# A change to a kernel

A Trainium2 kernel in raw Bass. Each change is traced through the code before it is run; then its result is given, and at the end why.

## The inputs

From the reference program:

~~~python
kernel_name = 'mk_sandwich_d1_jaxref_r8_91a45b'
~~~

The reference program's inputs, by name, type and shape:

~~~text
L0_attn_hidden_states: float32 [4, 512, 512]
L0_attn_q_codes: int32 [512, 4096]
L0_attn_q_scales: float32 [4, 4096]
L0_attn_k_codes: int32 [512, 1024]
L0_attn_k_scales: float32 [4, 1024]
L0_attn_v_codes: int32 [512, 1024]
L0_attn_v_scales: float32 [4, 1024]
L0_attn_o_codes: int32 [4096, 512]
L0_attn_o_scales: float32 [32, 512]
L0_ffn_gate_w: int32 [1376, 512]
L0_ffn_gate_s: float32 [1376]
L0_ffn_up_w: int32 [1376, 512]
L0_ffn_up_s: float32 [1376]
L0_ffn_down_w: int32 [512, 1376]
L0_ffn_down_s: float32 [512]
~~~

## The kernel

This version passes the check below. Parts that the changes do not touch are left out, as marked.

~~~python
import math
from contextlib import ExitStack
import concourse.bass as bass
from concourse import mybir
F32 = mybir.dt.float32
F16 = mybir.dt.float16
I32 = mybir.dt.int32
BF16 = mybir.dt.bfloat16
ALU = mybir.AluOpType
ACT = mybir.ActivationFunctionType
AX = mybir.AxisListType.X
P = 128
NB, S, D = 4, 512, 512
NH, NKV, HD = 32, 8, 128
GS = 128
HG = NH // NKV
KT = D // P
TT = S // P
NT = NB * TT
UNITS = NKV * NB
QW, KW = HG * HD, HD
GW = QW + 2 * KW
DFF = 1376
FT = -(-DFF // P)
FLAST = DFF - (FT - 1) * P
CHUNKS = GW // P
CROWS = NKV * CHUNKS
EXACT = 0
TINY = 1e-30
EPS = 1e-5
X_UP = 16.0
W_UP = 1024.0
P_UP = 4096.0
O_UP = 16.0
H_DOWN = 1.0 / 16.0
QK_UP = 16.0
SCORE_SCALE = float(HD) ** -0.5 / (QK_UP * QK_UP)
MASKED = 2.0 ** 30
NO_MINIMUM = 3.0e38
EXP_UP = math.log(P_UP)
GROUPS = ((3,), (2,), (1, 0))
ORDER = (3, 2, 1, 0)
NG = len(GROUPS)
DONE = (1, 2, 4)
S_AT = {3: (0, 0), 2: (1, 0), 1: (2, 0), 0: (2, 256)}
P_AT = {3: 0, 2: 512, 1: 896, 0: 1152}
PW = 1280
BLOCKS = PW // P
RING = 4
FULL = (("K", "Q0"), ("Q1",), ("Q2", "V"), ("Q3",))
LAST = (("Y0",), ("Y1",), ("Y2", "X0"), ("Y3", "X1"))
START = ("K", "Q0", "Q1", "Q2", "V", "Q3")
ROPED = tuple(piece for piece in START if piece != "V")
def slot_sequence(pieces):
    return pieces[:1] + ("O0", "O1", "O2") + pieces[1:] + ("O3",)
def sequence(slots):
    return tuple(x for pieces in slots for x in slot_sequence(pieces))
ENTRIES = len(sequence(FULL))
def place(slots, h, name):
    return sum(len(slot_sequence(p)) for p in slots[:h]) + slot_sequence(slots[h]).index(name)
def bank_of(U_parity, e):
    return (ENTRIES * U_parity + e) % RING
def pieces_before(U):
    return len(START) * (U + 1)
def outs_before(U):
    return HG * KT * U - 3 * KT
def made(U, r, h, slots):
    return [(U + 1, 1 - r, piece, bank_of(r, place(slots, h, piece)), pieces_before(U) + START.index(piece) + 1)
            for piece in slots[h] if piece[0] in "KVQ"]
def made_before(U, r, h, slots):
    return made(U, r, h - 1, slots) if h else made(U - 1, 1 - r, HG - 1, FULL)
def made_two_before(U, r, h, slots):
    return made(U, r, h - 2, slots) if h > 1 else made(U - 1, 1 - r, HG - 2 + h, FULL)
def rope_index(V, piece):
    return len(ROPED) * V + ROPED.index(piece)
ROPE_BUF = {"K": 0, "Q0": 1, "Q1": 2, "Q2": 0, "Q3": 2}
BUF_USERS = {buf: tuple(piece for piece in ROPED if ROPE_BUF[piece] == buf) for buf in range(3)}
def swaps_landed(V, piece):
    users = BUF_USERS[ROPE_BUF[piece]]
    return 32 * (len(users) * V + users.index(piece) + 1)
def buffer_before(V, piece):
    users = BUF_USERS[ROPE_BUF[piece]]
    at = users.index(piece)
    return rope_index(V, users[at - 1]) + 1 if at else rope_index(V - 1, users[-1]) + 1
def after(eng, sem, value):
    if isinstance(value, int) and value <= 0:
        return
    eng.wait_ge(sem, value)
def flat(ap):
    return ap.rearrange("p a w -> p (a w)")
def layer(nc, x, w_codes, w_scales, o_codes, o_scales,
          gate_t, gate_s, up_t, up_s, down_t, down_s, cos_t, sin_t, ident_in, mask_in,
          head_scales, keep_in, scratch, out):
    ctx = ExitStack()
    with ctx:
        def sem(name):
            return ctx.enter_context(nc.semaphore(name))
        def psum(name, shape):
            return ctx.enter_context(nc.psum_tensor(name, shape, F32))
        def sb(name, shape, dt, where=ctx):
            return where.enter_context(nc.sbuf_tensor(name, shape, dt))
        ps_s = psum("ps_s", [P, 3, 512])
        ps_o = psum("ps_o", [P, 512])
        ps_p = psum("ps_p", [P, RING, 512])
        gu_bank = [ps_s[:, 0, :], ps_s[:, 1, :], ps_s[:, 2, :], ps_o[:, :]]
        row_bank = [ps_p[:, 2, :], ps_p[:, 3, :], ps_o[:, :]]
        turn_bank = [ps_p[:, 2, :], ps_p[:, 3, :]]
        y = sb("y", [P, NB, KT, S], F32)
        x_hi = sb("x_hi", [P, KT, NB * S], F16)
        x_lo = sb("x_lo", [P, KT, NB * S], F16)
        ffn_w = sb("ffn_w", [P, 2 * KT * DFF + FT * D], F16)
        gate_w = ffn_w[:, 0:KT * DFF].rearrange("p (k f) -> p k f", k=KT)
        up_w = ffn_w[:, KT * DFF:2 * KT * DFF].rearrange("p (k f) -> p k f", k=KT)
        down_w = ffn_w[:, 2 * KT * DFF:].rearrange("p (k d) -> p k d", k=FT)
        pts = ffn_w[:, 2 * KT * DFF:2 * KT * DFF + 4 * PW].rearrange("p (b k q) -> p b k q", k=BLOCKS, q=P)
        pt_hi, pt_lo = pts[:, 0:2, :, :], pts[:, 2:4, :, :]
        xs = ffn_w[:, 0:2 * NT * D].bitcast(F32).rearrange("p (t d) -> p t d", d=D)
        gate_f = sb("gate_f", [P, FT], F32)
        up_f = sb("up_f", [P, FT], F32)
        ident = sb("ident", [P, P], F32)
        stats = sb("stats", [P, 4, 6], F32)
        mv = sb("mv", [P, 4, 2], F32)
        ve = sb("ve", [P, 4], F32)
        rstd = sb("rstd", [P, 4], F32)
        minus_half = sb("minus_half", [P, 4], F32)
        swap = sb("swap", [P, 3, S], F32)
        rot = sb("rot", [P, 3, S], F32)
        xres, xn = swap, rot
        att = ctx.enter_context(ExitStack())
        w_hi = sb("w_hi", [P, 2 * KT, GW], F16, att)
        w_lo = sb("w_lo", [P, 2 * KT, GW], F16, att)
        wo = sb("wo", [P, 2 * HG, D], F16, att)
        w_code = sb("w_code", [P, 2, GW], I32, att)
        w_scale = sb("w_scale", [P, 2, GW], F32, att)
        o_code = sb("o_code", [P, D], I32, att)
        wo_scale = sb("wo_scale", [P, NH, KT], F32, att)
        k_hi = sb("k_hi", [P, 2, S], F16, att)
        k_lo = sb("k_lo", [P, 2, S], F16, att)
        v_hi = sb("v_hi", [P, 2, S], F16, att)
        v_lo = sb("v_lo", [P, 2, S], F16, att)
        q_hi = sb("q_hi", [P, HG, S], F16, att)
        q_lo = sb("q_lo", [P, HG, S], F16, att)
        other = sb("other", [P, 3, S], F32, att)
        prob = sb("prob", [P, 2, PW], F32, att)
        p_hi = sb("p_hi", [P, PW], F16, att)
# ... lines 146 to 253 left out
        def rows_of(t):
            return y[:, t // TT, :, (t % TT) * P:(t % TT + 1) * P]
        def w_product(n):
            return prob[:, n % 2, 0:GW] if isinstance(n, int) and n < KT else w_scale[:, n % 2, :]
        block = ctx.enter_context(nc.Block())
        @block.sync
        def _(sp):
            def load_x(b):
                sp.dma_start(xs[:, b * TT:(b + 1) * TT, :],
                             x[b].rearrange("(t p) d -> p t d", p=P)).then_inc(x_in[b], 16)
            def load_code(n, buf):
                G, k = (n >> 2) & (NKV - 1), n & (KT - 1)
                sp.dma_start(w_code[:, buf, :],
                             w_codes[bass.ds(G, 1), bass.ds(k * P, P), :].rearrange("a p w -> p (a w)")
                             ).then_inc(w_in[buf], 16)
            def load_scale(n, buf):
                G, k = (n >> 2) & (NKV - 1), n & (KT - 1)
                sp.dma_start(w_scale[:, buf, :],
                             scratch[bass.ds(k, 1), bass.ds(G, 1), :].rearrange("k a w -> (k a) w").to_broadcast([P, GW])
                             ).then_inc(w_in[buf], 16)
            def load_w(n, buf):
                if n < KT + 2:
                    after(sp, w_prod, n - 1)
                else:
                    sp.wait_ge(w_lod, n - 1)
                sp.sem_inc(sp_passed)
                load_code(n, buf)
                load_scale(n, buf)
            def load_o(m):
                after(sp, o_cent, m)
                sp.sem_inc(sp_passed)
                H = m & (NH - 1)
                sp.dma_start(o_code[:, :], o_codes[bass.ds(H * P, P), :]).then_inc(o_in, 16)
            def swap_halves(V, vpar, piece):
                buf = ROPE_BUF[piece]
                after(sp, rot_sum, buffer_before(V, piece))
                sp.sem_inc(sp_passed)
                sp.wait_ge(other_done, rope_index(V, piece) + 1)
                sp.sem_inc(sp_passed)
                sp.dma_start(swap[0:64, buf, :], other[64:128, buf, :]).then_inc(swap_in[buf], 16)
                sp.dma_start(swap[64:128, buf, :], other[0:64, buf, :]).then_inc(swap_in[buf], 16)
            def turn_p_hi(n, hp):
                after(sp, oq_ps, n - 1)
                sp.sem_inc(sp_passed)
                sp.wait_ge(p_hid, n + 1)
                sp.sem_inc(sp_passed)
                sp.dma_start_transpose(pt_hi[:, hp, :, :], p_hi[:, :]).then_inc(pt_hi_in, 16)
            def turn_p_lo(n, hp):
                sp.wait_ge(p_lod, n + 1)
                sp.sem_inc(sp_passed)
                sp.dma_start_transpose(pt_lo[:, hp, :, :], p_lo[:, :]).then_inc(pt_lo_in, 16)
            def turn_o(n, hp):
                after(sp, o_ps, (n - 1) * KT)
                sp.sem_inc(sp_passed)
                sp.wait_ge(oq_lod, n + 1)
                sp.sem_inc(sp_passed)
                sp.dma_start_transpose(ot[:, hp, :, :], flat(o_parts[:, :, :])).then_inc(ot_in, 16)
# ... lines 311 to 342 left out
            def load_res(t):
                after(sp, m_res, t - 1)
                sp.dma_start(xres[:, t % 2, :], x[t // TT, (t % TT) * P:(t % TT + 1) * P, :]).then_inc(res_in[t % 2], 16)
            def unit(U, r, slots=FULL, first=False, more=True, last=False):
                for h in range(HG):
                    n = U * HG + h
                    if first and h == 0:
                        swap_halves(0, 0, "Q3")
                    else:
                        for V, vpar, piece, bank, taken in made_before(U, r, h, slots):
                            if piece != "V":
                                swap_halves(V, vpar, piece)
                    turn_p_hi(n, h % 2)
                    turn_p_lo(n, h % 2)
                    if not (first and h < 2):
                        turn_o(n - 2, h % 2)
                    if first:
                        load_o(h + 1)
                    elif h == 0 and not last:
                        load_o(U + HG)
                    if h == 3 and more:
                        load_w(U + 6, r)
                    if last:
                        if h == 0:
                            sp.wait_ge(rot_sum, len(ROPED) * UNITS)
                        load_res(h)
# ... lines 369 to 388 left out
        def _(pool):
# ... lines 390 to 392 left out
            def rstd_batch(b):
                pool.wait_ge(ln_ve, b + 1)
                pool.tensor_tensor(rstd[:, :], ve[:, :], minus_half[:, :], ALU.pow).then_inc(ln_rstd, 1)
            def rope_add(V, vpar, piece, taken):
                buf = ROPE_BUF[piece]
                pool.wait_ge(piece_dve, taken)
                pool.sem_inc(pool_passed)
                pool.wait_ge(swap_in[buf], swaps_landed(V, piece))
                pool.sem_inc(pool_passed)
                pool.tensor_tensor(rot[:, buf, :], rot[:, buf, :], swap[:, buf, :], ALU.add).then_inc(rot_sum, 1)
            def rope_low(V, vpar, piece):
                buf = ROPE_BUF[piece]
                hi, lo = (k_hi[:, vpar, :], k_lo[:, vpar, :]) if piece == "K" else \
                    (q_hi[:, int(piece[1]), :], q_lo[:, int(piece[1]), :])
                pool.wait_ge(rot_hi, rope_index(V, piece) + 1)
                pool.sem_inc(pool_passed)
                pool.tensor_tensor(lo, rot[:, buf, :], hi, ALU.subtract).then_inc(rot_lo, 1)
            def p_low(n, hp):
                after(pool, pt_lo_in, 16 * n)
                pool.sem_inc(pool_passed)
                pool.wait_ge(p_hid, n + 1)
                pool.sem_inc(pool_passed)
                pool.tensor_tensor(p_lo[:, :], prob[:, hp, :], p_hi[:, :], ALU.subtract).then_inc(p_lod, 1)
            def o_low(n):
                after(pool, ot_in, 16 * n)
                pool.sem_inc(pool_passed)
                pool.wait_ge(oq_hid, n + 1)
                pool.sem_inc(pool_passed)
                pool.tensor_tensor(o_lo, o_f[:, :], o_hi, ALU.subtract).then_inc(oq_lod, 1)
            def dequant(n, buf):
                pool.wait_ge(w_in[buf], 32 * ((n >> 1) + 1))
                pool.sem_inc(pool_passed)
                centred = w_code[:, buf, :].bitcast(F32)
                pool.tensor_scalar(centred, w_code[:, buf, :], -8.0, W_UP, ALU.add, ALU.mult).then_inc(w_centred, 1)
                pool.wait_ge(w_centred, n - KT)
                pool.sem_inc(pool_passed)
                pool.tensor_tensor(w_product(n), centred, w_scale[:, buf, :], ALU.mult).then_inc(w_prod, 1)
            def start_rope(piece):
                rope_add(0, 0, piece, START.index(piece) + 1)
            for b in range(NB):
                pool.memset(y[:, b, :, :], 0.0).then_inc(y_zero, 1)
# ... lines 434 to 445 left out
            def power(q):
                pool.wait_ge(m_ve, q + 1)
                pool.tensor_tensor(rstd[:, q % 4:q % 4 + 1], ve[:, q % 4:q % 4 + 1], minus_half[:, 0:1],
                                   ALU.pow).then_inc(m_rstd, 1)
            def unit(U, r, slots, last=False, first=False):
                for h in range(HG):
                    n = U * HG + h
                    p_low(n, h % 2)
                    if first and h < 2:
                        if h == 1:
                            rope_low(0, 0, "Q3")
                    else:
                        o_low(n - 2)
                        for V, vpar, piece, bank, taken in made_two_before(U, r, h, slots):
                            if piece != "V":
                                rope_low(V, vpar, piece)
                    if first and h == 0:
                        start_rope("Q3")
                    else:
                        for V, vpar, piece, bank, taken in made_before(U, r, h, slots):
                            if piece != "V":
                                rope_add(V, vpar, piece, taken)
                    if h == 1 and not last:
                        dequant(U + 5, 1 - r)
                    if last and h:
                        power(2 * h - 1)
                    if last:
                        power(2 * h)
# ... lines 474 to 494 left out
        def _(act):
            def w_high(n, up=1.0):
                act.wait_ge(w_prod, n + 1)
                act.activation(flat(w_hi[:, bass.ds(n & (2 * KT - 1), 1), :]), w_product(n), ACT.Copy,
                               scale=up).then_inc(w_hid, 1)
            def o_centre(m):
                act.wait_ge(o_in, 16 * (m + 1))
                act.activation(flat(wo[:, bass.ds(m & (2 * HG - 1), 1), :]), o_code[:, :], ACT.Copy,
                               bias=-8.0).then_inc(o_cent, 1)
            def xt_high(b):
                for t in range(b * TT, (b + 1) * TT):
                    act.wait_ge(xt_ps, t + 1)
                    act.activation(x_hi[:, :, t * P:(t + 1) * P],
                                   row_bank[t % 3].rearrange("p (k c) -> p k c", k=KT),
                                   ACT.Copy, scale=X_UP).then_inc(xt_hi, 1)
            def rope_high(V, vpar, piece):
                buf = ROPE_BUF[piece]
                if piece == "K":
                    dst = k_hi[:, vpar, :]
                    after(act, s_ps, (V - 1) * HG * NG)
                else:
                    dst = q_hi[:, int(piece[1]), :]
                    after(act, s_ps, ((V - 1) * HG + int(piece[1]) + 1) * NG)
                act.wait_ge(rot_sum, rope_index(V, piece) + 1)
                act.activation(dst, rot[:, buf, :], ACT.Copy).then_inc(rot_hi, 1)
            def v_high(V, vpar, bank, taken):
                act.wait_ge(piece_ps, taken)
                after(act, oq_ps, (V - 1) * HG)
                act.activation(v_hi[:, vpar, :], ps_p[:, bank, :], ACT.Copy,
                               scale=O_UP / (X_UP * W_UP)).then_inc(v_hid, 1)
            def exps(n, hp, g):
# ... lines 526 to 535 left out
            def p_high(n, hp):
                after(act, pt_hi_in, 16 * n)
                after(act, p_lod, n)
                act.wait_ge(exp_done, (n + 1) * TT)
                act.activation(p_hi[:, :], prob[:, hp, :], ACT.Copy).then_inc(p_hid, 1)
# ... lines 541 to 550 left out
            def rows_out(t, bank):
                act.wait_ge(y_ps, t + 1)
                act.activation(rows_of(t), bank.rearrange("p (k c) -> p k c", k=KT), ACT.Copy).then_inc(y_read, 1)
            def xn_high(t, bank):
                act.wait_ge(m_xt, t + 1)
                act.activation(x_hi[:, :, t * P:(t + 1) * P], bank.rearrange("p (k c) -> p k c", k=KT),
                               ACT.Copy, scale=X_UP).then_inc(m_xhi, 1)
# ... lines 558 to 568 left out
            o_centre(0)
            v_high(0, 0, START.index("V") % 2, START.index("V") + 1)
            rope_high(0, 0, "Q1")
            xt_high(3)
# ... lines 573 to 577 left out
            def ffn_scales():
                act.wait_ge(sc_in, 32)
                act.mul(gate_f[:, :], gate_f[:, :], 1.0 / X_UP).then_inc(sc_cv, 1)
                act.mul(up_f[:, :], up_f[:, :], H_DOWN / X_UP).then_inc(sc_cv, 1)
            def unit(U, r, slots, last=False, first=False):
                for h in range(HG):
                    n = U * HG + h
                    if first and h:
                        o_centre(h)
                    if not (first and h < 2):
                        o_norm(n - 2, (h - 2) % HG)
                    if h == 3 and not last:
                        after(act, o_ps, outs_before(U) + 4)
                        o_centre(U + HG)
                    if h == 2 and not last:
                        act.wait_ge(piece_ps, pieces_before(U))
                        w_high(U + 5)
                    more = not (last and h == HG - 1)
                    if more:
                        exps(n + 1, (h + 1) % 2, 0)
                        exps(n + 1, (h + 1) % 2, 1)
                        exps(n + 1, (h + 1) % 2, 2)
                        p_high(n + 1, (h + 1) % 2)
                    if first and h == 0:
                        rope_high(0, 0, "Q3")
                    else:
                        for V, vpar, piece, bank, taken in made_before(U, r, h, slots):
                            if piece != "V":
                                rope_high(V, vpar, piece)
                    for V, vpar, piece, bank, taken in made(U, r, h, slots):
                        if piece == "V":
                            v_high(V, vpar, bank, taken)
                    for piece in slots[h]:
                        if piece[0] in "XY":
                            (xn_high if piece[0] == "X" else rows_out)(
                                int(piece[1]), ps_p[:, bank_of(r, place(slots, h, piece)), :])
            unit(0, 0, FULL, first=True)
            unit(1, 1, FULL)
# ... lines 616 to 621 left out
            o_norm(UNITS * HG - 1, HG - 1)
            xn_high(TT - 2, ps_p[:, 0, :])
            xn_high(TT - 1, ps_p[:, 1, :])
            act.wait_ge(sc_in, 48)
            act.mul(down_f[:, :], down_f[:, :], 1.0 / H_DOWN).then_inc(sc_cv, 1)
            act.wait_ge(sc_cv, 4)
            def hidden_high(c, f):
                j = c * FT + f
                rows = P if f < FT - 1 else FLAST
                act.wait_ge(hid_done, j + 1)
                after(act, d_ps, c * TT)
                act.activation(h_hi[0:rows, f, :], hid[0:rows, j % 2, :], ACT.Copy).then_inc(h_hid, 1)
# ... lines 634 to 649 left out
        def _(pe):
            pe.wait_ge(const_in, 16)
            def xt(b):
                for t in range(b * TT, (b + 1) * TT):
                    pe.wait_ge(ln_done, t + 1)
                    after(pe, xt_lo, t - 2)
                    for k in range(KT):
                        mm = pe.transpose(row_bank[t % 3][:, k * P:(k + 1) * P], xs[:, t, k * P:(k + 1) * P], ident[:, :])
                    mm.then_inc(xt_ps, 1)
            def by_half(weights):
                return weights.rearrange("p (g k) w -> p g k w", g=2)
            def project(V, batch, piece, bank):
                a = QW if piece == "K" else int(piece[1]) * HD
                half = (V >> 2) & 1
                x0 = batch * S
                for k in range(KT):
                    if isinstance(V, int) and V == 0:
                        pe.wait_ge(w_hid if k == EXACT else w_lod, k + 1)
                    wh, wl = (flat(by_half(part)[:, bass.ds(half, 1), k, a:a + HD]) for part in (w_hi, w_lo))
                    xh, xl = x_hi[:, k, x0:x0 + S], x_lo[:, k, x0:x0 + S]
                    pe.matmul(ps_p[:, bank, :], wh, xh, start=(k == 0), stop=False)
                    mm = pe.matmul(ps_p[:, bank, :], wh, xl, start=False, stop=False)
                    if k != EXACT:
                        mm = pe.matmul(ps_p[:, bank, :], wl, xh, start=False, stop=(k == KT - 1))
                mm.then_inc(piece_ps, 1)
            def project_v(V, batch, bank):
                half = (V >> 2) & 1
                x0 = batch * S
                a = QW + KW
                for k in range(KT):
                    wh, wl = (flat(by_half(part)[:, bass.ds(half, 1), k, a:a + HD]) for part in (w_hi, w_lo))
                    for i in range(TT):
                        o = ps_p[:, bank, i * HD:(i + 1) * HD]
                        xh, xl = (part[:, k, x0 + i * P:x0 + (i + 1) * P] for part in (x_hi, x_lo))
                        pe.matmul(o, xh, wh, start=(k == 0 and i == 0), stop=False)
                        pe.matmul(o, xh, wl, start=False, stop=False)
                        mm = pe.matmul(o, xl, wh, start=False, stop=(k == KT - 1 and i == TT - 1))
                mm.then_inc(piece_ps, 1)
            def output(U, h, hp, nt, bank):
                w = flat(by_half(wo)[:, bass.ds((U >> 2) & 1, 1), h, nt * P:(nt + 1) * P])
                pe.matmul(ps_p[:, bank, :], w, flat(ot[:, hp, 0:TT, :]), start=True, stop=False)
                pe.matmul(ps_p[:, bank, :], w, flat(ot[:, hp, TT:2 * TT, :]), start=False, stop=True).then_inc(o_ps, 1)
            def scores(n, U, upar, h, g):
                if g == 0:
                    pe.wait_ge(rot_lo, rope_index(U, f"Q{h}") + 1)
                    after(pe, low_done, n * TT)
                for i in GROUPS[g]:
                    bank, col = S_AT[i]
                    w = (i + 1) * P
                    o = ps_s[:, bank, col:col + w]
                    qh, ql = q_hi[:, h, i * P:(i + 1) * P], q_lo[:, h, i * P:(i + 1) * P]
                    pe.matmul(o, qh, k_hi[:, upar, 0:w], start=True, stop=False)
                    pe.matmul(o, qh, k_lo[:, upar, 0:w], start=False, stop=False)
                    mm = pe.matmul(o, ql, k_hi[:, upar, 0:w], start=False, stop=True)
                mm.then_inc(s_ps, 1)
            def attend(n, upar, hp, v_taken):
# ... lines 706 to 709 left out
                for i in ORDER:
                    o = ps_o[:, i * P:(i + 1) * P]
                    for j in range(i + 1):
                        vh, vl = v_hi[:, upar, j * HD:(j + 1) * HD], v_lo[:, upar, j * HD:(j + 1) * HD]
                        ph, pl = (part[:, hp, P_AT[i] // P + j, :] for part in (pt_hi, pt_lo))
                        pe.matmul(o, ph, vh, start=(i == ORDER[0] and j == 0), stop=False)
                        pe.matmul(o, ph, vl, start=False, stop=False)
                        mm = pe.matmul(o, pl, vh, start=False, stop=(i == ORDER[-1]))
                mm.then_inc(oq_ps, 1)
            def turn_y(t, bank):
                for k in range(KT):
                    mm = pe.transpose(bank[:, k * P:(k + 1) * P],
                                      y[:, t // TT, k, (t % TT) * P:(t % TT + 1) * P], ident[:, :])
                mm.then_inc(y_ps, 1)
            def turn_xn(t, bank):
                pe.wait_ge(m_xn, t + 1)
                for k in range(KT):
                    mm = pe.transpose(bank[:, k * P:(k + 1) * P], xn[:, t % 2, k * P:(k + 1) * P], ident[:, :])
                mm.then_inc(m_xt, 1)
            def start_piece(j):
                after(pe, piece_dve, j - 1)
                if j == 0:
                    pe.wait_ge(xt_lo, TT)
                (project_v(0, 0, j % 2) if START[j] == "V" else project(0, 0, START[j], j % 2))
            xt(0)
            start_piece(0)
            start_piece(1)
            xt(1)
            start_piece(2)
            start_piece(3)
            xt(2)
            start_piece(4)
            for g in range(NG):
                scores(0, 0, 0, 0, g)
            xt(3)
            start_piece(5)
            def unit(U, b, slots, last=False, first=False):
                r = b % 2
                names = sequence(slots)
                idle = place(slots, 3, "O0") if first else 0
                def bank_free(e):
                    if first and e < RING + idle:
                        skipped = [x for x, name in enumerate(names[:idle]) if name[0] == "O"]
                        used = [x for x in range(e) if x not in skipped and bank_of(r, x) == bank_of(r, e)]
                        pe.wait_ge(piece_dve, len(START) + sum(q[0] in "KVQ" for q in names[:used[-1] + 1]) if used
                                   else len(START))
                        return
                    back = e - RING
                    ahead = names[back] if back >= 0 else sequence(FULL)[back]
                    if back < 0:
                        tail = sequence(FULL)[back + 1:] if back < -1 else ()
                        outs = outs_before(U) - sum(q[0] == "O" for q in tail)
                        pieces = pieces_before(U) - sum(q[0] in "KVQ" for q in tail)
                    else:
                        outs = outs_before(U) + sum(q[0] == "O" for q in names[:back + 1])
                        pieces = pieces_before(U) + sum(q[0] in "KVQ" for q in names[:back + 1])
                    if ahead[0] == "O":
                        after(pe, o_add, outs)
                    elif ahead[0] == "Y":
                        pe.wait_ge(y_read, int(ahead[1]) + 1)
                    elif ahead[0] == "X":
                        pe.wait_ge(m_xlo, int(ahead[1]) + 1)
                    else:
                        pe.wait_ge(piece_dve, pieces)
                def out_tile(n, h, nt):
                    if first and h < 3:
                        return
                    e = place(slots, h, f"O{nt}")
                    bank_free(e)
                    if nt == 0:
                        pe.wait_ge(ot_in, 16 * (n - 2))
                    if h < 3:
                        output(U - 1, h + 1, (h + 1) % 2, nt, bank_of(r, e))
                    else:
                        if first:
                            pe.wait_ge(o_cent, 1)
                        elif b == 0 and nt == 0:
                            pe.wait_ge(o_cent, U + HG)
                        output(U, 0, 0, nt, bank_of(r, e))
                for h in range(HG):
                    n = U * HG + h
                    more = not (last and h == HG - 1)
                    nxt = (n + 1, U, r, h + 1) if h < HG - 1 else (n + 1, U + 1, (r + 1) % 2, 0)
                    if h > 1:
                        attend(n - 2, r, h % 2, pieces_before(U - 1) + START.index("V") + 1)
                    elif not first:
                        attend(n - 2, 1 - r, h % 2, pieces_before(U - 2) + START.index("V") + 1)
                    if more:
                        for g in range(NG):
                            scores(*nxt, g)
                    for entry in slot_sequence(slots[h]):
                        if entry[0] == "O":
                            out_tile(n, h, int(entry[1]))
                            continue
                        e = place(slots, h, entry)
                        if first and h == 0:
                            pe.wait_ge(xt_lo, NT)
                        bank_free(e)
                        bank = ps_p[:, bank_of(r, e), :]
                        if entry[0] == "Y":
                            turn_y(int(entry[1]), bank)
                        elif entry[0] == "X":
                            turn_xn(int(entry[1]), bank)
                        else:
                            if b == NB - 1 and entry == START[0]:
                                pe.wait_ge(w_lod, U + 5)
                            if entry == "V":
                                project_v(U + 1, (b + 1) % NB, bank_of(r, e))
                            else:
                                project(U + 1, (b + 1) % NB, entry, bank_of(r, e))
            unit(0, 0, FULL, first=True)
            unit(1, 1, FULL)
            for U in range(2, UNITS - 1):
                unit(U, U % NB, FULL)
            unit(UNITS - 1, NB - 1, LAST, last=True)
            outs = outs_before(UNITS) + 3 * KT
            def last_output(h, nt, bank):
                if nt == 0:
                    pe.wait_ge(ot_in, 16 * ((UNITS - 1) * HG + h + 1))
                output(UNITS - 1, h, h % 2, nt, bank)
            attend(UNITS * HG - 2, (UNITS - 1) % 2, 0, 0)
            pe.wait_ge(m_xlo, 2)
            pe.wait_ge(y_read, TT)
            pe.wait_ge(o_add, outs - 3 * KT)
            for nt in range(KT):
                last_output(1, nt, nt)
            attend(UNITS * HG - 1, (UNITS - 1) % 2, 1, 0)
            pe.wait_ge(o_add, outs - 3 * KT + 1)
            turn_xn(TT - 2, ps_p[:, 0, :])
            pe.wait_ge(o_add, outs - 3 * KT + 2)
            turn_xn(TT - 1, ps_p[:, 1, :])
            for nt in range(KT):
                pe.wait_ge(o_add, outs - 2 * KT)
                if nt == 2:
                    pe.wait_ge(m_xlo, TT)
                last_output(2, nt, (nt + 2) % RING)
            for nt in range(KT):
                pe.wait_ge(o_add, outs - 2 * KT + nt + 1)
                last_output(3, nt, (nt + 2) % RING)
            pe.wait_ge(oq_norm, UNITS * HG * TT)
            pe.wait_ge(ffn_in, 2 * KT * 16)
            for c in range(NB):
                for f in range(FT):
                    j = c * FT + f
                    rows = P if f < FT - 1 else FLAST
                    if f == 0:
                        pe.wait_ge(m_xlo, (c + 1) * TT)
                    if c + 1 < NB and f in (0, 2, 4, 6):
                        t = (c + 1) * TT + f // 2
                        pe.wait_ge(y_read, t)
                        if t == TT:
                            pe.wait_ge(o_add, outs)
                        turn_y(t, turn_bank[0])
                    if c + 1 < NB and f in (4, 6, 8, 10):
                        t = (c + 1) * TT + (f - 4) // 2
                        pe.wait_ge(m_xlo, t)
                        turn_xn(t, turn_bank[1])
                    after(pe, silu_done, j - 1)
                    after(pe, hid_done, j - 1)
                    for w, bank, done in ((gate_w, 2 * (j % 2), g_ps), (up_w, 2 * (j % 2) + 1, u_ps)):
                        o = gu_bank[bank][0:rows, :]
                        for k in range(KT):
                            wk = w[:, k, f * P:f * P + rows]
                            pe.matmul(o, wk, x_hi[:, k, c * S:(c + 1) * S], start=(k == 0), stop=False)
                            mm = pe.matmul(o, wk, x_lo[:, k, c * S:(c + 1) * S], start=False, stop=(k == KT - 1))
                        mm.then_inc(done, 1)
                for i in range(TT):
                    t = c * TT + i
                    after(pe, z_done, t - 1)
                    if t == 0:
                        pe.wait_ge(down_in, 32)
                    for f in range(FT):
                        rows = P if f < FT - 1 else FLAST
                        w = down_w[0:rows, f, :]
                        if i == 0:
                            pe.wait_ge(h_lod, c * FT + f + 1)
                        pe.matmul(ps_p[:, t % 2, :], h_hi[0:rows, f, i * P:(i + 1) * P], w, start=(f == 0), stop=False)
                        mm = pe.matmul(ps_p[:, t % 2, :], h_lo[0:rows, f, i * P:(i + 1) * P], w,
                                       start=False, stop=(f == FT - 1))
                    mm.then_inc(d_ps, 1)
        @block.vector
        def _(dve):
            def w_low(n, up=1.0, exact=False):
                dve.wait_ge(w_hid, n + 1)
                at = bass.ds(n & (2 * KT - 1), 1)
                a = QW + KW if exact else 0
                dve.scalar_tensor_tensor(flat(w_lo[:, at, a:GW]), w_product(n)[:, a:GW], up, flat(w_hi[:, at, a:GW]),
                                         ALU.mult, ALU.subtract).then_inc(w_lod, 1)
            def exact_rows():
                dve.wait_ge(rows_in, 32)
                dve.tensor_copy(row_round, scale_rows[:, EXACT, :]).then_inc(row_step, 1)
                dve.tensor_scalar(row_sum, scale_rows[:, EXACT, :], TINY, None, ALU.add).then_inc(row_step, 1)
                dve.wait_ge(row_step, 2)
                dve.reciprocal(row_inv, row_sum).then_inc(row_step, 1)
                dve.wait_ge(row_step, 3)
                dve.scalar_tensor_tensor(row_ratio, row_round, TINY, row_inv, ALU.add, ALU.mult).then_inc(row_step, 1)
                dve.wait_ge(row_step, 4)
                dve.tensor_scalar(row_ratio, row_ratio, 1.0, keep[:, 0:1], ALU.subtract, ALU.mult).then_inc(row_step, 1)
                dve.wait_ge(row_step, 5)
                dve.tensor_scalar(row_ratio, row_ratio, 1.0, None, ALU.add).then_inc(row_step, 1)
# ... lines 910 to 923 left out
            def dequant(n, buf):
                dve.wait_ge(w_in[buf], 32 * ((n >> 1) + 1))
                if isinstance(n, int) and n < KT:
                    after(dve, w_lod, n - 1)
                dve.sem_inc(dve_passed)
                dve.scalar_tensor_tensor(w_product(n), w_code[:, buf, :], -8.0, w_scale[:, buf, :],
                                         ALU.add, ALU.mult).then_inc(w_prod, 1)
            def norm_stats(b):
                for i in range(TT):
                    dve.wait_ge(x_in[b], 16) if b else dve.wait_ge(x0_in[i], 16)
                    dve.bn_stats(stats[:, i, :], xs[:, b * TT + i, :]).then_inc(ln_stat, 1)
                for i in range(TT):
                    dve.wait_ge(ln_stat, 2 * TT * b + TT)
                    dve.bn_aggr(mv[:, i, :], stats[:, i, :]).then_inc(ln_stat, 1)
                dve.wait_ge(ln_stat, 2 * TT * (b + 1))
                dve.tensor_scalar(ve[:, :], mv[:, :, 1], EPS, None, ALU.add).then_inc(ln_ve, 1)
            def norm_rows(b):
                dve.wait_ge(ln_rstd, b + 1)
                for i in range(TT):
                    t = b * TT + i
                    dve.tensor_scalar(xs[:, t, :], xs[:, t, :], mv[:, i, 0:1], rstd[:, i:i + 1],
                                      ALU.subtract, ALU.mult).then_inc(ln_done, 1)
            def xt_low(b):
                for t in range(b * TT, (b + 1) * TT):
                    dve.wait_ge(xt_hi, t + 1)
                    dve.scalar_tensor_tensor(x_lo[:, :, t * P:(t + 1) * P],
                                             row_bank[t % 3].rearrange("p (k c) -> p k c", k=KT), X_UP,
                                             x_hi[:, :, t * P:(t + 1) * P], ALU.mult, ALU.subtract).then_inc(xt_lo, 1)
            def take(V, vpar, piece, bank, taken):
                if piece == "V":
                    dve.wait_ge(v_hid, V + 1)
                    dve.sem_inc(dve_passed)
                    dve.scalar_tensor_tensor(v_lo[:, vpar, :], ps_p[:, bank, :], O_UP / (X_UP * W_UP),
                                             v_hi[:, vpar, :], ALU.mult, ALU.subtract).then_inc(piece_dve, 1)
                else:
                    buf = ROPE_BUF[piece]
                    dve.wait_ge(piece_ps, taken)
                    dve.sem_inc(dve_passed)
                    after(dve, swap_in[buf], swaps_landed(V, piece) - 32)
                    dve.sem_inc(dve_passed)
                    G = (V >> 2) & (NKV - 1)
                    f = factor[:, bass.ds(NH + G if piece == "K" else G * HG + int(piece[1]), 1)]
                    dve.scalar_tensor_tensor(other[:, buf, :], ps_p[:, bank, :], f, sin[:, :],
                                             ALU.mult, ALU.mult).then_inc(other_done, 1)
                    after(dve, rot_lo, buffer_before(V, piece))
                    dve.sem_inc(dve_passed)
                    dve.scalar_tensor_tensor(rot[:, buf, :], ps_p[:, bank, :], f, cos[:, :],
                                             ALU.mult, ALU.mult).then_inc(piece_dve, 1)
            def start_piece(j):
                if j == 0:
                    dve.wait_ge(table_in, 64)
                take(0, 0, START[j], j % 2, j + 1)
            def add_output(U, b, h, nt, bank, n):
                dve.wait_ge(o_ps, n + 1)
                tile = y[:, b, nt, :]
                scale = wo_scale[:, bass.ds(((U >> 2) & (NKV - 1)) * HG + h, 1), nt]
                dve.scalar_tensor_tensor(tile, ps_p[:, bank, :], scale, tile, ALU.mult, ALU.add).then_inc(o_add, 1)
            def lows(n, hp, g):
                if g == 0:
                    after(dve, p_lod, n - 1)
                    dve.sem_inc(dve_passed)
                dve.wait_ge(s_ps, n * NG + g + 1)
                dve.sem_inc(dve_passed)
                for i in GROUPS[g]:
                    bank, col = S_AT[i]
                    w = (i + 1) * P
                    dve.tensor_tensor_reduce(prob[:, hp, P_AT[i]:P_AT[i] + w], ps_s[:, bank, col:col + w],
                                             mask[:, S - w:], -SCORE_SCALE, NO_MINIMUM, ALU.add, ALU.min,
                                             accum_out=low[:, hp, i:i + 1]).then_inc(low_done, 1)
            def invert(n, h):
                dve.wait_ge(exp_done, (n + 1) * TT)
                dve.reciprocal(inv_sum[:, h, :], exp_sum[:, h % 2, :]).then_inc(inv_done, 1)
            exact_rows()
            norm_stats(0)
            dequant(0, 0)
            norm_rows(0)
            dequant(1, 1)
            w_low(0, W_UP, exact=True)
            xt_low(0)
            dequant(2, 0)
            w_low(1, W_UP)
            dequant(3, 1)
            w_low(2, W_UP)
            w_low(3, W_UP)
            norm_stats(1)
            exact_factors()
            norm_rows(1)
            start_piece(0)
            start_piece(1)
            xt_low(1)
            norm_stats(2)
            start_piece(2)
            norm_rows(2)
            start_piece(3)
            xt_low(2)
            norm_stats(3)
            start_piece(4)
            norm_rows(3)
            dequant(4, 0)
            xt_low(3)
            w_low(4, W_UP, exact=True)
            dve.wait_ge(mask_set, 1)
            for g in range(NG):
                lows(0, 0, g)
            start_piece(5)
            dve.wait_ge(y_zero, NB)
            dve.wait_ge(sc_cv, 1)
            step, asked = [0], [0]
            def link(ins):
                step[0] += 1
                ins.then_inc(m_step, 1)
                dve.wait_ge(m_step, step[0])
            def statistics(source):
                q = asked[0] % 4
                asked[0] += 1
                link(dve.bn_stats(stats[:, q, :], source))
                link(dve.bn_aggr(mv[:, q, :], stats[:, q, :]))
                dve.tensor_scalar(ve[:, q:q + 1], mv[:, q, 1:2], EPS, None, ALU.add).then_inc(m_ve, 1)
            def newest():
                dve.wait_ge(m_rstd, asked[0])
                return (asked[0] - 1) % 4
            def rows_first(t):
                dve.wait_ge(y_read, t + 1)
                statistics(rows_of(t))
            def rows_add(t):
                q = newest()
                link(dve.tensor_scalar(rows_of(t), rows_of(t), mv[:, q, 0:1], rstd[:, q:q + 1],
                                       ALU.subtract, ALU.mult))
                dve.wait_ge(res_in[t % 2], 16 * (t // 2 + 1))
                dve.tensor_tensor(rows_of(t), rows_of(t), xres[:, t % 2, :].rearrange("p (k c) -> p k c", k=KT),
                                  ALU.add).then_inc(m_res, 1)
                dve.wait_ge(m_res, t + 1)
                statistics(rows_of(t))
            def to_xn(t):
                q = newest()
                if t == 0:
                    dve.wait_ge(rot_lo, len(ROPED) * UNITS)
                after(dve, m_xt, t - 1)
                dve.tensor_scalar(xn[:, t % 2, :].rearrange("p (k c) -> p k c", k=KT), rows_of(t), mv[:, q, 0:1],
                                  rstd[:, q:q + 1], ALU.subtract, ALU.mult).then_inc(m_xn, 1)
            def xn_low(t, bank):
                dve.wait_ge(m_xhi, t + 1)
                dve.scalar_tensor_tensor(x_lo[:, :, t * P:(t + 1) * P], bank.rearrange("p (k c) -> p k c", k=KT), X_UP,
                                         x_hi[:, :, t * P:(t + 1) * P], ALU.mult, ALU.subtract).then_inc(m_xlo, 1)
            def add_last(h, nt, bank):
                add_output(UNITS - 1, NB - 1, h, nt, bank, outs_before(UNITS) + (h - 1) * KT + nt)
            def unit(U, b, slots, last=False, first=False):
                r = b % 2
                def out_tile(h, nt):
                    bank = bank_of(r, place(slots, h, f"O{nt}"))
                    before = outs_before(U) + h * KT + nt
                    if h > 2:
                        add_output(U, b, 0, nt, bank, before)
                    elif not first:
                        add_output(U - 1, (b - 1) % NB, h + 1, nt, bank, before)
                for h in range(HG):
                    n = U * HG + h
                    hp = (h + 1) % 2
                    more = not (last and h == HG - 1)
                    if more:
                        for g in range(NG):
                            lows(n + 1, hp, g)
                    invert(n, h)
                    if last and h:
                        rows_add(h - 1)
                    taken_now = {item[2]: item for item in made(U, r, h, slots)}
                    for entry in slot_sequence(slots[h]):
                        if entry[0] == "O":
                            out_tile(h, int(entry[1]))
                        elif entry[0] == "X":
                            xn_low(int(entry[1]), ps_p[:, bank_of(r, place(slots, h, entry)), :])
                        elif entry in taken_now and entry != "V":
                            take(*taken_now[entry])
                    if "V" in taken_now:
                        take(*taken_now["V"])
                    if h == 3 and not last:
                        w_low(U + 5, exact=(b + 5) % KT == EXACT)
                    if last and h:
                        to_xn(h - 1)
                    if last:
                        rows_first(h)
            unit(0, 0, FULL, first=True)
            unit(1, 1, FULL)
            for U in range(2, UNITS - 1):
                unit(U, U % NB, FULL)
            unit(UNITS - 1, NB - 1, LAST, last=True)
            def hidden_low(c, f):
                j = c * FT + f
                rows = P if f < FT - 1 else FLAST
                dve.wait_ge(h_hid, j + 1)
                dve.tensor_tensor(h_lo[0:rows, f, :], hid[0:rows, j % 2, :], h_hi[0:rows, f, :],
                                  ALU.subtract).then_inc(h_lod, 1)
            rows_add(TT - 1)
            for nt in range(KT):
                add_last(1, nt, nt)
            to_xn(TT - 1)
            xn_low(TT - 2, ps_p[:, 0, :])
            xn_low(TT - 1, ps_p[:, 1, :])
            for h in (2, 3):
                for nt in range(KT):
                    add_last(h, nt, (nt + 2) % RING)
            dve.wait_ge(sc_cv, 4)
            def finish(t):
                i = t % TT
                q = newest()
                link(dve.tensor_scalar(z[:, i, :], z[:, i, :], mv[:, q, 0:1], rstd[:, q:q + 1],
                                       ALU.subtract, ALU.mult))
                zi = z[:, i, :].rearrange("p (k c) -> p k c", k=KT)
                dve.tensor_tensor(zi, zi, rows_of(t), ALU.add).then_inc(out_rdy, 1)
            for c in range(NB):
                for f in range(FT):
                    j = c * FT + f
                    rows = P if f < FT - 1 else FLAST
                    if c + 1 < NB and f in (4, 6, 8, 10):
                        xn_low((c + 1) * TT + (f - 4) // 2, turn_bank[1])
                    dve.wait_ge(silu_done, j + 1)
                    dve.wait_ge(u_ps, j + 1)
                    after(dve, h_lod, j - 1)
                    dve.scalar_tensor_tensor(hid[0:rows, j % 2, :], gu_bank[2 * (j % 2) + 1][0:rows, :],
                                             up_f[0:rows, f:f + 1], silu[0:rows, j % 2, :],
                                             ALU.mult, ALU.mult).then_inc(hid_done, 1)
                    if f:
                        hidden_low(c, f - 1)
                    if c + 1 < NB:
                        t = (c + 1) * TT + f // 2
                        if f in (2, 4, 6, 8):
                            to_xn(t - 1)
                        if f in (0, 2, 4, 6):
                            rows_first(t)
                        if f in (1, 3, 5, 7):
                            rows_add(t)
                hidden_low(c, FT - 1)
                for i in range(TT):
                    t = c * TT + i
                    dve.wait_ge(d_ps, t + 1)
                    after(dve, out_dma[i], 16 * c)
                    dve.tensor_tensor(z[:, i, :], ps_p[:, t % 2, :], down_f[:, :], ALU.mult).then_inc(z_done, 1)
                    dve.wait_ge(z_done, t + 1)
                    statistics(z[:, i, :])
                    finish(t)
def rope_tables():
    import numpy as np
    f32 = np.float32
    inv = f32(1.0) / f32(10000.0) ** (np.arange(0, HD, 2, dtype=f32) / f32(HD))
    angle = np.arange(S, dtype=f32)[:, None] * inv[None, :]
    up = f32(QK_UP / (X_UP * W_UP))
    cos, sin = np.cos(angle).T * up, np.sin(angle).T * up
    return np.concatenate([cos, cos]).astype(f32), np.concatenate([sin, -sin]).astype(f32)
def halves(a):
    import numpy as np
    r, c = a.shape
    return np.ascontiguousarray(a.reshape(r, c // HD, HD // 2, 2).transpose(0, 1, 3, 2).reshape(r, c))
def by_group(*arrays):
    import numpy as np
    return np.concatenate([a.reshape(a.shape[0], NKV, -1).transpose(1, 0, 2) for a in arrays], axis=2)
def by_head(a):
    return a.reshape(-1, HD).T
def by_partition(scales):
    import numpy as np
    return np.pad(scales, (0, FT * P - DFF)).reshape(FT, P).T
def kernel(**inputs):
    import numpy as np
    import concourse.bacc as bacc
    from concourse.bass_utils import run_bass_kernel_spmd
    given = {k.replace("L0_", "").replace("attn_", "").replace("ffn_", ""): np.asarray(v) for k, v in inputs.items()}
    cos, sin = rope_tables()
    arrays = {
# ... lines 1191 to 1201 left out
        "keep_in": np.tile((np.arange(CHUNKS) < (QW + KW) // P).astype(np.float32), NKV)[:, None],
# ... lines 1203 to 1205 left out
    args = [nc.dram_tensor(k, v.shape, mybir.dt.from_np(v.dtype), kind="ExternalInput").ap() for k, v in arrays.items()]
    out = nc.dram_tensor("out", (NB, S, D), F32, kind="ExternalOutput").ap()
    scratch = nc.dram_tensor("scratch", (KT, NKV, GW), F32, kind="Internal").ap()
    layer(nc, *args, scratch, out)
    return run_bass_kernel_spmd(nc, [arrays], core_ids=[0]).results[0]["out"]
~~~

## The check

Each version is built for the chip and then run in the instruction-level simulator with its race detector on. The run must end, and the outputs must be finite and agree with the reference within bounds. A version can fail by a data race, a semaphore race, a deadlock, NaN or inf, wrong values, a read of memory that it has not written, or a refusal by the build. The simulator fills memory that was never written with NaN and refuses most reads of bytes that still belong to an earlier tile.

## Change 1, to the kernel above

~~~diff
--- before.py
+++ after.py
@@ -52,7 +52,7 @@
 START = ("K", "Q0", "Q1", "Q2", "V", "Q3")
 ROPED = tuple(piece for piece in START if piece != "V")
 def slot_sequence(pieces):
-    return pieces[:1] + ("O0", "O1", "O2") + pieces[1:] + ("O3",)
+    return ("O0", "O1", "O2") + pieces + ("O3",)
 def sequence(slots):
     return tuple(x for pieces in slots for x in slot_sequence(pieces))
 ENTRIES = len(sequence(FULL))
@@ -797,26 +797,26 @@
                     if more:
                         for g in range(NG):
                             scores(*nxt, g)
-                    for entry in slot_sequence(slots[h]):
-                        if entry[0] == "O":
-                            out_tile(n, h, int(entry[1]))
-                            continue
-                        e = place(slots, h, entry)
+                    for nt in range(KT - 1):
+                        out_tile(n, h, nt)
+                    for piece in slots[h]:
+                        e = place(slots, h, piece)
                         if first and h == 0:
                             pe.wait_ge(xt_lo, NT)
                         bank_free(e)
                         bank = ps_p[:, bank_of(r, e), :]
-                        if entry[0] == "Y":
-                            turn_y(int(entry[1]), bank)
-                        elif entry[0] == "X":
-                            turn_xn(int(entry[1]), bank)
+                        if piece[0] == "Y":
+                            turn_y(int(piece[1]), bank)
+                        elif piece[0] == "X":
+                            turn_xn(int(piece[1]), bank)
                         else:
-                            if b == NB - 1 and entry == START[0]:
+                            if b == NB - 1 and piece == START[0]:
                                 pe.wait_ge(w_lod, U + 5)
-                            if entry == "V":
+                            if piece == "V":
                                 project_v(U + 1, (b + 1) % NB, bank_of(r, e))
                             else:
-                                project(U + 1, (b + 1) % NB, entry, bank_of(r, e))
+                                project(U + 1, (b + 1) % NB, piece, bank_of(r, e))
+                    out_tile(n, h, 3)
             unit(0, 0, FULL, first=True)
             unit(1, 1, FULL)
             for U in range(2, UNITS - 1):
@@ -1083,19 +1083,21 @@
                     if more:
                         for g in range(NG):
                             lows(n + 1, hp, g)
+                    for nt in range(KT - 1):
+                        out_tile(h, nt)
                     invert(n, h)
                     if last and h:
                         rows_add(h - 1)
-                    taken_now = {item[2]: item for item in made(U, r, h, slots)}
-                    for entry in slot_sequence(slots[h]):
-                        if entry[0] == "O":
-                            out_tile(h, int(entry[1]))
-                        elif entry[0] == "X":
-                            xn_low(int(entry[1]), ps_p[:, bank_of(r, place(slots, h, entry)), :])
-                        elif entry in taken_now and entry != "V":
-                            take(*taken_now[entry])
-                    if "V" in taken_now:
-                        take(*taken_now["V"])
+                    for piece in slots[h]:
+                        if piece[0] == "X":
+                            xn_low(int(piece[1]), ps_p[:, bank_of(r, place(slots, h, piece)), :])
+                    for V, vpar, piece, bank, taken in made(U, r, h, slots):
+                        if piece != "V":
+                            take(V, vpar, piece, bank, taken)
+                    out_tile(h, 3)
+                    for V, vpar, piece, bank, taken in made(U, r, h, slots):
+                        if piece == "V":
+                            take(V, vpar, piece, bank, taken)
                     if h == 3 and not last:
                         w_low(U + 5, exact=(b + 5) % KT == EXACT)
                     if last and h:
~~~

### Trace

1. Hunks, in the diff's order.
 - `slot_sequence`: the ring order of a slot becomes O0, O1, O2, all pieces, O3. It moves every `place`, every `bank_of` bank in `ps_p`, and `idle`.
 - PE `unit`: the loop is split into three `out_tile`, the pieces, then `out_tile(n, h, 3)`. It touches `ps_p` and the waits in `bank_free`.
 - DVE `unit`: three `out_tile` go before `invert` and `rows_add`. After those come X pieces, the non-V takes, O3, and V. It touches `o_add`, `piece_dve`, `m_xlo`, `inv_done`.

2. New positions for FULL.
 - h0: O0 0, O1 1, O2 2, K 3, Q0 4, O3 5.
 - h1: O 6, 7, 8, Q1 9, O3 10.
 - h2: O 11, 12, 13, Q2 14, V 15, O3 16.
 - h3: O 17, 18, 19, Q3 20, O3 21.
 ENTRIES stays 22, so an odd unit is offset by 2 banks and two units by 44 = 0 mod 4. LAST gives h0: 0, 1, 2, Y0 3, O3 4; h1: 5, 6, 7, Y1 8, O3 9; h2: 10, 11, 12, Y2 13, X0 14, O3 15; h3: 16, 17, 18, Y3 19, X1 20, O3 21. It also has 22 entries.

3. Do producers and consumers name the same bank? PE uses `bank_of(r, e)` with `place`. DVE and ACT use `made(...)`, or `bank_of(r, place(...))`, which read the same function. The PE loop visits exactly the order of the new `slot_sequence`, so ring distance equals issue distance. This closes on `e = place(slots, h, piece)`.

4. First unit, `bank_free`. `idle` is now `place(slots, 3, "O0")` = 17, so the special branch covers e < 21.
 - K, e=3, bank 3: `used` is empty, wait `piece_dve` 6. Bank 3 was a `row_bank`; `pe.wait_ge(xt_lo, NT)` precedes it, covering t=13 (bank 3) and t=15 (bank 2).
 - Q0, e=4, bank 0: wait 6, which covers all starting pieces in banks 0 and 1.
 - Q1, e=9, bank 1: 5 and 1 are skipped, wait 6. Q2, e=14, bank 2: wait 6.
 - V, e=15, bank 3: last used 3, so 6+1 = 7, the take of K.
 - O0 at 17: last used 9, wait 9 (Q1). O1 at 18: 14, wait 10 (Q2). O2 at 19: 15, wait 11 (V). Q3 at 20: 16, 12 and 8 are skipped outputs, 4 is Q0, wait 8.
 - O3 at 21: general branch, back 17, outs = -12 + 13 = 1, wait `o_add` 1.
 Each value is the consumer of the bank's last real user.

5. Negative indices for later units. The FULL tail is O1, O2, Q3, O3. For e=0, back -4 is O1, the tail holds two outputs, wait outs_before-2. e=1 waits outs_before-1. e=2 is Q3 with no later piece, wait `pieces_before(U)`. e=3 waits outs_before. For U=1 these are 2, 3, 12 and 4, and unit 0 produced 4 adds and pieces up to 12. They agree.

6. Can a middle unit deadlock, since DVE now handles outputs before `invert` and K after them? PE waits by iteration:
 - h0: O1, O2, Q3, O3 of the preceding slot; then Q0 on O0, and O3 on O1.
 - h1: O0 on O2; O1 on K; O2 on Q0; Q1 on O3 of h0; O3 on O0.
 - h2: O0 on O1; O1 on O2; O2 on Q1; Q2 on O3 of h1; V on O0; O3 on O1.
 - h3: O0 on O2; O1 on Q2; O2 on V; Q3 on O3 of h2; O3 on O0.
 Every wait names a preceding iteration or O0/O1 of the current one, which DVE finishes first. V's take is last in DVE's h2, before h3. It waits `v_hid`, which ACT raises at the end of its h2 after exps that need only PE's h2 scores and DVE's `lows(n+1)` on them, which come first in DVE's h2. No cycle appears.

7. Does the delayed `invert(n)` starve anyone? `o_norm(n)` is issued at ACT iteration n+2. DVE's O0..O2 at n need PE outputs of head n-3, gated by `ot_in` 16*(n-2), i.e. `turn_o(n-3)` from SP iteration n-1, which needs inversions up to n-3. Parts of `exps` and `o_norm` are left out, yet any wait of `exps(n+2)` on `invert(n)` is met: `exps(n+2)` sits in ACT iteration n+1, and DVE reaches `invert(n)` in iteration n with nothing from that ACT iteration. The order of `invert(n)` before `lows(n+2)` on DVE is unchanged too.

8. Rope buffers. K's take in unit U needs `rot_lo` past Q2 of V=U. Pool does that `rope_low` at U, h0 by `made_two_before`, after `p_low(n)` and `o_low(n-2)`. Neither depends on DVE work behind K's take. Q1 needs Q3's low at pool h1, equally free. `piece_dve` order remains K, Q0, Q1, Q2, V, Q3, as `taken` numbers it.

9. In-place adds to `y`: the Trainium skill (VectorE page) warns that the DRAIN does not make a same-engine read-after-write safe. Are adds m and m+4 to one tile ordered by a semaphore? Output m sits at entry e_m; the PE entry e_m+4 waits for its `o_add` and is at or before output m+4, since four outputs span at least four entries. DVE then waits `o_ps`. In unit 0, entry 21 waits `o_add` 1 before output 4 at unit 1's e=0. Closed.

10. Last unit, r=1.
 - Y0 at e=3 waits `o_add` outs_before(31). It reads batch 0, whose last adds were in unit 29, so `y` is complete.
 - h1: entries 5, 6 wait +2, +3; entry 7 waits `y_read` 1; Y1 waits O3 of h0; entry 9 waits O0. DVE's `rows_first(0)` needs `y_read` 1, from ACT's end of h0. `rows_add(0)` needs `power(0)` at pool h0 and `load_res(0)`, which needs `rot_sum` 160, finished by pool's `rope_add` ahead of `power(0)`.
 - h2: entry 12 waits `y_read` 2; Y2 waits O3 of h1; X0 waits O0 and `m_xn` 1, from `to_xn(0)` at DVE h1. That needs `power(1)` at pool h1, fed by `rows_add(0)`. No later output is required.
 - h3: 17 waits `y_read` 3, 18 waits `m_xlo` 1, Y3 waits O3 of h2, X1 waits O0 and `m_xn` 2, and entry 21 waits O1.
 DVE's X0 needs `m_xhi` 1; ACT issues rows_out(2) and then xn_high(0), matching PE's Y2, X0.

11. Tail. The final users are O2 (bank 0), Y3 (bank 1), X1 (bank 2), O3 (bank 3). `m_xlo` 2, `y_read` TT and `o_add` 500 are waited before `last_output(1, nt, nt)`. All four banks are covered, as is the later use of banks 0 and 1 by `turn_xn` through `o_add` 501 and 502.

12. PSUM collisions and accumulation. The Trainium skill (PSUM page) requires bank-level guarding and says `first_mm` clears a whole bank's bits. Each ring entry owns its bank until its reader has signalled, so no open group shares a bank. V's two readers, ACT then DVE, are ordered by `v_hid`. Attend's own waits are partly left out, but its place in PE order is unchanged.

13. Weight and output-code reuse: `w_high(U+5)` waits `pieces_before(U)` and `o_centre(U+HG)` waits outs_before(U)+4. Both counts come from work whose totals per iteration did not move. K of a new group waits `w_lod` U+5, met by DVE in unit U-1 at h3. No new memory or operand forms occur.

14. Weighing: no fault found. The riskiest accesses are the first unit's K write into bank 3, closed by `pe.wait_ge(xt_lo, NT)`, and the last unit's interleaving of Y/X with outputs, closed by `bank_free`. A pass is forecast, with residual doubt for left-out lines.

Verdict before the run: it passes the check (chance of passing: 93 in 100).

### Result

The version passed the check. It also gave the right result on a Trainium2 chip.

## Why change 1 passed

A near version deadlocked:

~~~text
DeadlockException: Deadlock detected!
simulate(): machine quiescent with 10 timeline(s) still parked — deadlock:
  Core 0: PE waits for DVE, DVE waits for PE.
  Core 0: PE is stuck at I-11218 (Matmult, kernel.py:690): piece_dve (Sem149) is 16 and must be >= 17. DVE I-23698 (TensorScalarPtr, kernel.py:956) would add 1, but comes 2 instructions after I-23695, where DVE is stuck; 175 more instructions would add to it.
  Core 0: DVE is stuck at I-23695 (TensorScalarPtr, kernel.py:980): o_ps (Sem172) is 15 and must be >= 16. PE I-11219 (Matmult, kernel.py:691) would add 1, but comes 1 instruction after I-11218, where PE is stuck; 496 more instructions would add to it.
[cut]
~~~

From that version to this one (the hunks that bear on the fault; one other is left out):

~~~diff
--- before.py
+++ after.py
@@ -53,5 +53,5 @@
 ROPED = tuple(piece for piece in START if piece != "V")
 def slot_sequence(pieces):
-    return pieces + ("O0", "O1", "O2", "O3")
+    return ("O0", "O1", "O2") + pieces + ("O3",)
 def sequence(slots):
     return tuple(x for pieces in slots for x in slot_sequence(pieces))
@@ -1084,17 +1084,19 @@
                         for g in range(NG):
                             lows(n + 1, hp, g)
+                    for nt in range(KT - 1):
+                        out_tile(h, nt)
                     invert(n, h)
                     if last and h:
                         rows_add(h - 1)
-                    taken_now = {item[2]: item for item in made(U, r, h, slots)}
-                    for entry in slot_sequence(slots[h]):
-                        if entry[0] == "O":
-                            out_tile(h, int(entry[1]))
-                        elif entry[0] == "X":
-                            xn_low(int(entry[1]), ps_p[:, bank_of(r, place(slots, h, entry)), :])
-                        elif entry in taken_now and entry != "V":
-                            take(*taken_now[entry])
-                    if "V" in taken_now:
-                        take(*taken_now["V"])
+                    for piece in slots[h]:
+                        if piece[0] == "X":
+                            xn_low(int(piece[1]), ps_p[:, bank_of(r, place(slots, h, piece)), :])
+                    for V, vpar, piece, bank, taken in made(U, r, h, slots):
+                        if piece != "V":
+                            take(V, vpar, piece, bank, taken)
+                    out_tile(h, 3)
+                    for V, vpar, piece, bank, taken in made(U, r, h, slots):
+                        if piece == "V":
+                            take(V, vpar, piece, bank, taken)
                     if h == 3 and not last:
                         w_low(U + 5, exact=(b + 5) % KT == EXACT)
~~~

The easiest place to break is slot h2, where DVE takes V last, after output O3: `out_tile(h, 3)` precedes the `take` for `piece == "V"`. PE must therefore be able to issue O3 without waiting for V's take.

`ps_p` is a ring of four banks, and `bank_free` makes entry e wait for the reader of entry e-4. With `return ("O0", "O1", "O2") + pieces + ("O3",)`, V is entry 15 and O3 is 16. O3 waits for O1 (entry 12), which DVE adds earlier. V's bank comes back at entry 19, O2 of h3, after DVE has taken V.

The near version put all outputs after the pieces: Q2 11, V 12, O0 to O3 13 to 16. O3 then reused V's bank. In unit 1 that wait is 12 + 5 = 17 on `piece_dve`, and the message shows it at 16. DVE, in `add_output`, needs `o_ps` 16 for the same O3, and it is at 15 (4 from unit 0, 4 + 4 from h0 and h1, 3 from h2). Its V take lies behind that wait. Unit 0 escaped because `if first and h < 3` skips those outputs.

The semaphore values come from the message, and the ring rule and take order from the code. No skill page is needed for the cycle.

The trace in hindsight. The forecast was right. Step 6 decided it: it lists O3 of h2 waiting on O1, O2 of h3 waiting on V, and V's take as last in DVE's h2. That is the real risk, though the closing step ranked two other places as riskiest. Recounted entries, `piece_dve` waits 6 to 11, the unit 1 values 2, 3, 12, 4 and the tail's 500 to 502 all agree. Step 1 overstates one point: the new order does not move every `place` and every bank. In FULL, Q0 (4), V (15) and the four O3 (5, 10, 16, 21) keep their entries and banks. Step 2 lists the right positions, so nothing later depends on it.

Step 6's "exps that need only PE's h2 scores" and step 7's account of `exps` and `o_norm` rest on left-out lines, as does step 12's trust in `attend`. The passing simulator run settles these for the check. The correct chip run is separate evidence, and for that run only.

To carry over. When entries of a bank ring are reordered while the consumer keeps its own order, check for each entry that the reader it waits for (here, of the entry four back) does not come behind the consumer of that same entry or of a later one; do so in the first unit that issues every entry, since unit 0 skips some.
